# Limiting how many row gathers of one tile are in flight in the embedding-bag kernel, with a per-tile table of earlier arrivals

A Trainium2 kernel in raw Bass, reviewed for correctness before it was run.

## The reference

~~~python
import numpy as np
import jax
import jax.numpy as jnp
def _softmax(x, axis=-1):
    return jax.nn.softmax(x, axis=axis)
def _gelu(x):
    return jax.nn.gelu(x, approximate=True)
def _silu(x):
    return jax.nn.silu(x)
def _sigmoid(x):
    return jax.nn.sigmoid(x)
def _layernorm(x, axis=-1, eps=1e-05):
    m = jnp.mean(x, axis=axis, keepdims=True)
    v = jnp.var(x, axis=axis, keepdims=True)
    return (x - m) / jnp.sqrt(v + eps)
def _scatter_add(tgt, idx, src, axis=0):
    return tgt.at[idx].add(src)
def _segment_sum(src, seg, n):
    return jax.ops.segment_sum(src, seg, n)
kernel_name = 'mk_rec_standalone_d1_rec_r8_12985b'
def setup_inputs(seed: int=0):
    np.random.seed(seed)
    _w = jnp.asarray
    def _rec_inputs():
        import jax
        import jax.numpy as jnp
        _rk = jax.random.key(seed)
        r_ids = jax.random.randint(jax.random.fold_in(_rk, 1), (512, 32, 20), 0, 12500, jnp.int32)
        r_lengths = jax.random.randint(jax.random.fold_in(_rk, 2), (512, 32), 0, 21, jnp.int32)
        return (r_ids, r_lengths)
    r_ids, r_lengths = _rec_inputs()
    def _L0_rec_setup():
        import jax, jax.numpy as jnp
        import numpy as np
        B, F, V, L, E = (512, 32, 12500, 20, 64)
        key = jax.random.key(seed)
        k1, k2, k3 = jax.random.split(key, 3)
        ids = jax.random.randint(k1, (B, F, L), 0, V, dtype=jnp.int64)
        lengths = jax.random.randint(k2, (B, F), 0, L + 1, dtype=jnp.int64)
        tables = jax.random.normal(k3, (F, V, E), dtype=jnp.float32) * 0.02
        return {'ids': ids, 'lengths': lengths, 'tables': tables}
    _L0_rec_all = _L0_rec_setup()
    _L0_rec_in = {k: v for k, v in _L0_rec_all.items() if k in ('tables',)}
    del _L0_rec_all
    return {'r_ids': r_ids, 'r_lengths': r_lengths, 'L0_rec_tables': _L0_rec_in['tables']}
def reference(r_ids, r_lengths, L0_rec_tables):
    import jax
    import jax.numpy as jnp
    def _L0_rec_ref(ids, lengths, tables):
        import jax, jax.numpy as jnp
        import numpy as np
        B, F, V, L, E = (512, 32, 12500, 20, 64)
        F_, V_, E_ = tables.shape
        Bq, _, L_ = ids.shape
        flat = tables.reshape(F_ * V_, E_)
        offs = jnp.arange(F_, dtype=ids.dtype)[None, :, None] * V_
        emb = flat[ids + offs]
        mask = (jnp.arange(L_) < lengths[..., None]).astype(emb.dtype)
        pooled = jnp.einsum('bfle,bfl->bfe', emb, mask)
        out = pooled.reshape(Bq, F_ * E_)
        return jnp.nan_to_num(out)
    y = _L0_rec_ref(r_ids, r_lengths, L0_rec_tables)
    return y
_drawn_inputs = setup_inputs
def setup_inputs(seed=0):
    import zlib
    import numpy as np
    out = dict(_drawn_inputs(seed))
    spreads = {}
    factors = {}
    for name, (base, spread) in spreads.items():
        noise = np.random.default_rng([zlib.crc32(name.encode()), seed]).standard_normal(out[name].shape)
        drawn = base * np.exp(spread * noise) if base else spread * noise
        out[name] = jnp.asarray(drawn.astype(out[name].dtype))
    for name, factor in factors.items():
        out[name] = (out[name] * factor).astype(out[name].dtype)
    return out
~~~

## The kernel before

This version passed the check below.

~~~python
from contextlib import ExitStack
import concourse.bass as bass
from concourse import mybir
P = 128
M = 18
TRIO = 3
GROUP = 2 * TRIO
SETS = 2
PARTS = 3
CHUNKS = 7
PER_CHUNK = 6
PAIRS = PER_CHUNK // 2
AHEAD = 2
BUFFERS = 8
SLOTS = BUFFERS // 2
PUT_AT = 0
PARTED_AT = {0: 9, 1: 13, 2: 17, 3: 21, 4: 25, 5: 29}
PARTED_BY_VECTOR = {12: 6}
ADDS = (0, 5, 8, 13), (2, 6, 11)
FIRST_ADD = 2, 8
DEPTHS_AT = CHUNKS
LOOKUPS_AT = {CHUNKS + 1: (1, 5), CHUNKS + 3: (5, 10), CHUNKS + 5: (10, 14), 2 * CHUNKS + 1: (14, M)}
READ_FIRST, READ_SECOND, CLEAN = 1, CHUNKS + 1, CHUNKS + 3
SKIP = 1 << 22
DMA_SCRATCH = 15 * 1024
FMAX = 3.4028234663852886e38
MAGIC = 12582912.0
BYTE_UNIT = 2.0 ** -6
UPPER = 256.0
ALU = mybir.AluOpType
ACT = mybir.ActivationFunctionType
F32 = mybir.dt.float32
F16 = mybir.dt.float16
BF16 = mybir.dt.bfloat16
F8 = mybir.dt.float8e3
I16 = mybir.dt.int16
I32 = mybir.dt.int32
U8 = mybir.dt.uint8
AX_X = mybir.AxisListType.X
def geometry(B, V):
    J = -(-V // P)
    HALF = B // 2
    return J, HALF, 1 + CHUNKS * PER_CHUNK
def build_embedding_bag(nc, ids, lengths, tables, lookup_ids, lookup_lengths, lookup_place, ramps, triangle,
                        out_counted, out_gathered):
    B, F, L = ids.shape
    _, V, E = tables.shape
    J, HALF, GROUPS = geometry(B, V)
    G = F - M
    BLOCKS = B // P
    TILES = BLOCKS * G
    RANKS = TILES * P
    RECORD = L + 1
    WIDE = J * TRIO
    ROOM = -(-WIDE // 4) * 4
    JC = J // CHUNKS
    CE = JC * E
    HALVES = M * 2
    N = HALVES * GROUPS
    P_COLUMNS = GROUPS + 1
    LAST = GROUPS - 1
    EVICTIONS = 1 + CHUNKS * PAIRS
    LAST_BAGS = HALF - LAST * GROUP
    LAST_WORDS = LAST_BAGS // 2
    BODIES = TILES // BUFFERS
    STAGES = 2 * CHUNKS
    assert TILES % BUFFERS == 0 and BUFFERS % 2 == 0 and BODIES > 1
    assert J % CHUNKS == 0 and GROUPS * GROUP >= HALF and PER_CHUNK % 2 == 0 and CHUNKS * PER_CHUNK == LAST
    assert STAGES % AHEAD == 0 and P_COLUMNS % 2 == 0 and L < 32 and LAST_BAGS == 4 and 2 * EVICTIONS % SETS == 0
    assert TRIO * L <= 64 and WIDE <= 512 and HALF == 2 * P and 2 * PARTS * E <= 512
    assert (M - 1) * V + J * P <= F * V and F * V + SKIP < 1 << 24
    table_rows = tables.rearrange("f v e -> (f v) e")
    sorted_records = nc.dram_tensor("sorted_records", (RANKS, RECORD), I32, kind="Internal").ap()
    counted_bags = out_counted.rearrange("(h b) n -> h b n", h=2)
    counted_rows = counted_bags[:, 0:LAST * GROUP].rearrange("h (g x s) n -> g s h x n", x=2, s=TRIO)
    STORES = 2 * TRIO + LAST_WORDS
    added_at = {}
    for f in range(M):
        for stage in ADDS[f % 2]:
            if (f, stage) >= FIRST_ADD and len(added_at) < TILES:
                added_at[f, stage] = len(added_at)
    LEFT = len(added_at)
    with ExitStack() as ctx:
        def sb(name, shape, dt):
            return ctx.enter_context(nc.sbuf_tensor(name, shape, dt))
        def psum(name, shape, dt):
            return ctx.enter_context(nc.psum_tensor(name, shape, dt))
        def sem(name):
            return ctx.enter_context(nc.semaphore(name))
        count_words = [sb(f"counts{h}", [P, J * HALF // 4], I32) for h in range(2)]
        words = [w[:].bitcast(I16).rearrange("p (j w) -> p j w", w=HALF // 2) for w in count_words]
        counts = [w[:].bitcast(F8).rearrange("p (j w x) -> p j w x", w=HALF // 2, x=2) for w in count_words]
        table = sb("table", [P, PARTS, J * E], F32)
        onehot_p = sb("onehot_p", [P, AHEAD, PAIRS + 1, P, 2], BF16)
        onehot_j = sb("onehot_j", [P, AHEAD, PER_CHUNK + 1, ROOM], BF16)
        ramp = sb("ramp", [P, 2 * P + ROOM], F16)
        place = sb("place", [P, 2], F32)
        worth = sb("worth", [P, 2], F16)
        after_lower = sb("after_lower", [P, 1], F32)
        back_a_slot = sb("back_a_slot", [P, 1], F32)
        lane = sb("lane", [P, 1], I32)
        minus_eye = sb("minus_eye", [P, P], BF16)
        p_of = sb("p_of", [P, HALVES, P_COLUMNS], F16)
        j_of = sb("j_of", [P, N], F16)
        pooled = sb("pooled", [P, BLOCKS * E], F32)
        pooled_rows = pooled[:].rearrange("p (h x e) -> p h x e", h=2, x=2)
        row_now = sb("row_now", [P, BUFFERS, RECORD], I32)
        rows = sb("rows", [P, BUFFERS, L * E], F32)
        zeros = sb("zeros", [P, L * E], F32)
        records = sb("records", [P, TILES, RECORD], I32)
        gathered = sb("gathered", [P, BUFFERS * E], F32)
        place_now = sb("place_now", [P, BUFFERS], I32)
        rank = sb("rank", [P, TILES], I32)
        depth = sb("depth", [P, TILES], I32)
        arrival = sb("arrival", [P, TILES], I32)
        is_nan = sb("is_nan", [P, max(BLOCKS, SLOTS) * E], U8)
        FIRST_HALVES = slice(0, 2)
        def columns(halves):
            return slice(halves.start * GROUPS, halves.stop * GROUPS)
        lookups = rows[:].rearrange("p s n -> p (s n)")
        look_id, look_len = (lookups[:, k * N:(k + 1) * N].bitcast(I32) for k in range(2))
        work_a, work_b = (lookups[:, k * N:(k + 1) * N] for k in range(2, 4))
        scratch = [table[:, part, (CHUNKS - 3) * CE:] for part in (1, 2)]
        at = [0, 0]
        def piece(n, dt=I32, where=0):
            at[where] += n
            v = scratch[where][:, at[where] - n:at[where]]
            return v if dt == F32 else v.bitcast(dt)
        id_tile = piece(TILES * L, where=1).rearrange("p (k n) -> p k n", k=BLOCKS)
        len_tile = piece(TILES, where=1)
        lens = piece(TILES, F32, where=1)
        first_row = piece(G * L, where=1).rearrange("p (f l) -> p f l", l=L)
        position = piece(G * L, F32, where=1).rearrange("p (f l) -> p f l", l=L)
        masked_words = piece(G * L, where=1)
        masked, spots = (x.rearrange("p (f l) -> p f l", l=L) for x in (masked_words.bitcast(F32), masked_words))
        value = piece(L + 1)
        last_rank = piece(TILES)
        length = piece(TILES, F32)
        has = piece((L + 1) * TILES, F32)
        until = piece((L + 1) * TILES, F32)
        before = piece(L + 1, F32)
        shift = piece(L + 1, F32)
        below = piece(L + 1, F32)
        rank_f, depth_f, arrival_f = (piece(TILES, F32, where=1) for _ in range(3))
        halves = piece(P + L + 1, F16, where=1)
        tri, has_sum, before_h = halves[:, 0:2 * P], halves[:, 2 * P:2 * P + L + 1], halves[:, 2 * P + L + 1:2 * (P + L + 1)]
        pairs = [psum(f"pairs{s}", [P, 2, 512], F32) for s in range(SETS)]
        rest = psum("rest", [P, 2, 512], F32)
        sums = [psum(f"sums{h}", [P, 512], F32) for h in range(2)]
        ramps_in = sem("ramps_in")
        first_lookups_in = sem("first_lookups_in")
        other_lookups_in = sem("other_lookups_in")
        lookups_weighed = sem("lookups_weighed")
        weighing_step = sem("weighing_step")
        rows_step = sem("rows_step")
        ranks_ready = sem("ranks_ready")
        lookups_read = sem("lookups_read")
        gather_ids_in = sem("gather_ids_in")
        triangle_in = sem("triangle_in")
        iotas_done = sem("iotas_done")
        prepared = sem("prepared")
        zeros_ready = sem("zeros_ready")
        table_in = [sem(f"table_in{c}") for c in range(CHUNKS)]
        rest_done = sem("rest_done")
        eye_ready = sem("eye_ready")
        rest_begun = sem("rest_begun")
        chunk_copied = sem("chunk_copied")
        rest_ready = sem("rest_ready")
        middle_ready = sem("middle_ready")
        low_ready = sem("low_ready")
        low_saved = sem("low_saved")
        parts_ready = sem("parts_ready")
        table_used = sem("table_used")
        onehots_ready = sem("onehots_ready")
        counted = sem("counted")
        counts_saved = sem("counts_saved")
        products_begun = sem("products_begun")
        sums_done = sem("sums_done")
        sums_read = sem("sums_read")
        pooled_scaled = sem("pooled_scaled")
        clean_step = sem("clean_step")
        pooled_ready = sem("pooled_ready")
        pooled_stored = sem("pooled_stored")
        lengths_in = sem("lengths_in")
        length_counts = sem("length_counts")
        ranked = sem("ranked")
        records_ready = sem("records_ready")
        records_out = sem("records_out")
        depths_ready = sem("depths_ready")
        buffer_ready = [sem(f"buffer_ready{k}") for k in range(BUFFERS)]
        rows_in = [sem(f"rows_in{k}") for k in range(BUFFERS)]
        fill_begun = sem("fill_begun")
        added = sem("added")
        gathered_ready = sem("gathered_ready")
        gathered_stored = [sem(f"gathered_stored{x}") for x in range(2)]
        def group(f, h, c, i):
            return f * (2 * GROUPS) + c * PER_CHUNK + (h * GROUPS + i + 1)
        def eviction(f, h, c, q):
            return f * (2 * EVICTIONS) + c * PAIRS + (h * EVICTIONS + q + 1)
        def eviction_at(stage, q):
            return eviction(stage // STAGES, stage // CHUNKS % 2, stage % CHUNKS, q)
        def slot(h, c, q):
            return (h * CHUNKS + c) * PAIRS + q
        by_vector = sorted(PARTED_BY_VECTOR.values())
        begun_in = {u: c for c, u in PARTED_AT.items()}
        PARTED = len(PARTED_AT)
        def parted(f, c):
            return f * PARTED + sorted(PARTED_AT).index(c) + 1
        def halves_of(c):
            return [slice(c * CE + x * CE // 2, c * CE + (x + 1) * CE // 2) for x in range(2)]
        def both_halves(part, c):
            return table[:, part, c * CE:(c + 1) * CE].rearrange("p (x n) -> p x n", x=2)
        def upper_halves(part):
            return table[:, part, :].bitcast(BF16).rearrange("p (n x) -> p n x", x=2)[:, :, 1]
        def lookup_group(c, i):
            return LAST if i < 0 else c * PER_CHUNK + i
        def onehot_set(h, c, i):
            return h % AHEAD if i < 0 else (h * CHUNKS + c) % AHEAD
        def buffer_p(i):
            return (0, 0) if i < 0 else (1 + i // 2, i % 2)
        def pair(h, c, q):
            return pairs[(h * EVICTIONS + c * PAIRS + q + 1) % SETS]
        def sorted_tile(t):
            return TILES - 1 - t // 2 if t % 2 == 0 else t // 2
        def column(t):
            return t % BUFFERS * BODIES + t // BUFFERS
        def known(n, below):
            return isinstance(n, int) and n < below
        block = ctx.enter_context(nc.Block())
        @block.sync
        def _(sp):
            first, other = columns(FIRST_HALVES), columns(slice(2, HALVES))
            sp.dma_start(place[:], lookup_place).then_inc(ramps_in, 16)
            sp.dma_start(look_id[:, first], lookup_ids[:, first]).then_inc(first_lookups_in, 16)
            sp.dma_start(look_len[:, first], lookup_lengths[:, first]).then_inc(first_lookups_in, 16)
            sp.dma_start(ramp[:, 0:2 * P + WIDE], ramps).then_inc(ramps_in, 16)
            def load(f, c):
                src = table_rows[f * V:f * V + J * P, :].rearrange("(p j) e -> p (j e)", j=J)
                sp.dma_start(table[:, 0, c * CE:(c + 1) * CE], src[:, c * CE:(c + 1) * CE]).then_inc(table_in[c], 16)
            def reload(f, c):
                if c < CHUNKS - 1:
                    sp.wait_ge(table_used, (f - 1) * (CHUNKS - 1) + c + 1)
                else:
                    sp.wait_ge(sums_done, 2 * f)
                load(f, c)
            def store(f):
                sp.wait_ge(pooled_ready, f + 1)
                for s in range(TRIO):
                    for h in range(2):
                        sp.dma_start(counted_rows[:, s, h, :, f * E:(f + 1) * E],
                                     pooled_rows[s:LAST * TRIO:TRIO, h]).then_inc(pooled_stored, 16)
                for w, there in enumerate((slice(LAST * GROUP, HALF, 3), slice(LAST * GROUP + 1, HALF - 1))):
                    sp.dma_start(counted_bags[:, there, f * E:(f + 1) * E],
                                 pooled_rows[LAST * TRIO + w:LAST * TRIO + w + 1]).then_inc(pooled_stored, 16)
            def fill_zeros(t):
                sp.dma_start(rows[:, t % BUFFERS, :], zeros[:]).then_inc(buffer_ready[t % BUFFERS], 16)
            def fill_records(t):
                s = sorted_tile(t)
                sp.dma_start(row_now[:, t % BUFFERS, :],
                             sorted_records[s * P:(s + 1) * P, :]).then_inc(buffer_ready[t % BUFFERS], 16)
            def refill(t):
                if t < TILES:
                    sp.wait_ge(added, t - BUFFERS + 1)
                    fill_zeros(t)
                    fill_records(t)
            for c in range(CHUNKS):
                load(0, c)
                if c == 2:
                    sp.dma_start(look_id[:, other], lookup_ids[:, other]).then_inc(other_lookups_in, 16)
                    sp.dma_start(look_len[:, other], lookup_lengths[:, other]).then_inc(other_lookups_in, 16)
            sp.wait_ge(zeros_ready, 1)
            sp.wait_ge(lookups_read, 1)
            for t in range(BUFFERS):
                fill_zeros(t)
            for f in range(1, M):
                for stage in range(STAGES):
                    if (f, stage) in added_at:
                        refill(added_at[f, stage] + BUFFERS)
                    if stage < CHUNKS:
                        reload(f, stage)
                    if (f, stage) == (1, CHUNKS):
                        sp.wait_ge(records_out, 16 * TILES)
                        for t in range(BUFFERS):
                            fill_records(t)
                    if stage == CLEAN + 1:
                        store(f - 1)
            for t in range(LEFT, TILES):
                refill(t + BUFFERS)
            store(M - 1)
            sp.wait_ge(pooled_stored, 16 * STORES * M)
        @block.gpsimd
        def _(pool):
            for out, pattern, base, by in (
                (value, [[1, L + 1]], 0, 0),
                (first_row, [[V, G], [0, L]], M * V, 0),
                (spots, [[0, G], [1, L]], 0, 0),
                (records[:, :, L], [[P, TILES]], 0, 1),
                (lane[:], [[1, 1]], 0, 1),
            ) + tuple(
                (last_rank[:, column(k):column(k) + BODIES],
                 [[(sorted_tile(k + BUFFERS) - sorted_tile(k)) * P, BODIES]], sorted_tile(k) * P + P - 1, 0)
                for k in range(BUFFERS)
            ):
                nc.gpsimd.iota(out, pattern=pattern, base=base, channel_multiplier=by).then_inc(iotas_done, 1)
            last_row = pool.to_reg(F * V - 1)
            def weigh_lookups():
                moved = 2 * L - 0.5
                pool.wait_ge(iotas_done, 5 + BUFFERS)
                nc.gpsimd.tensor_scalar(worth[:, 0:1], lane[:], 63.5, UPPER - 1, ALU.is_gt, ALU.mult).then_inc(weighing_step, 1)
                nc.gpsimd.tensor_scalar(worth[:, 1:2], lane[:], moved, UPPER - 1, ALU.is_gt, ALU.mult).then_inc(weighing_step, 1)
                nc.gpsimd.tensor_scalar(back_a_slot[:], lane[:], moved, -1.0, ALU.is_gt, ALU.mult).then_inc(weighing_step, 1)
                nc.gpsimd.tensor_scalar(after_lower[:], lane[:], 63.5, 1.0, ALU.is_gt, ALU.mult).then_inc(weighing_step, 1)
                pool.wait_ge(weighing_step, 4)
                nc.gpsimd.tensor_tensor(back_a_slot[:], back_a_slot[:], after_lower[:], ALU.add).then_inc(lookups_weighed, 1)
                nc.gpsimd.tensor_scalar(worth[:], worth[:], 1.0, 1.0, ALU.add, ALU.mult).then_inc(lookups_weighed, 1)
            def rows_of_block(k):
                idx = records[:, k * G:(k + 1) * G, 0:L]
                of_bag = lens[:, k * G:(k + 1) * G].unsqueeze(2).to_broadcast([P, G, L])
                if k:
                    pool.wait_ge(records_ready, k)
                nc.gpsimd.tensor_tensor(masked, position, of_bag, ALU.subtract).then_inc(rows_step, 1)
                nc.gpsimd.tensor_tensor(idx, id_tile[:, k, :].rearrange("p (f l) -> p f l", l=L), first_row,
                                        ALU.add).then_inc(rows_step, 1)
                pool.wait_ge(rows_step, 3 * k + 4)
                nc.gpsimd.tensor_scalar(spots, masked, 0.0, float(SKIP), ALU.is_ge, ALU.mult).then_inc(rows_step, 1)
                pool.wait_ge(rows_step, 3 * k + 5)
                nc.gpsimd.tensor_tensor(idx, idx, spots, ALU.add).then_inc(records_ready, 1)
            weigh_lookups()
            nc.gpsimd.memset(zeros[:], 0.0).then_inc(zeros_ready, 1)
            pool.wait_ge(lengths_in, 16)
            nc.gpsimd.tensor_copy(lens, len_tile).then_inc(rows_step, 1)
            nc.gpsimd.tensor_copy(position, spots).then_inc(rows_step, 1)
            pool.wait_ge(gather_ids_in, 16)
            pool.wait_ge(rows_step, 2)
            for k in range(BLOCKS):
                rows_of_block(k)
            pool.wait_ge(ranks_ready, 1)
            for k in range(BLOCKS):
                pool.wait_ge(records_ready, k + 1)
                for t in range(k * G, (k + 1) * G):
                    nc.gpsimd.indirect_dma_start(
                        out=sorted_records, out_offset=bass.IndirectOffsetOnAxis(ap=rank[:, t:t + 1], axis=0),
                        in_=records[:, t, :], in_offset=None).then_inc(records_out, 16)
            pool.wait_ge(depths_ready, 1)
            def gather(b, k):
                pool.wait_ge(buffer_ready[k], b * 32 + 32)
                pool.sem_inc(fill_begun, 1)
                n = pool.value_load(depth[0:1, bass.ds(b + column(k), 1)], min_val=1, max_val=L)
                with ExitStack() as deeper:
                    for l in range(L):
                        if l:
                            deeper.enter_context(pool.If(n > l))
                        nc.gpsimd.indirect_dma_start(
                            out=rows[:, k, l * E:(l + 1) * E], out_offset=None, in_=table_rows,
                            in_offset=bass.IndirectOffsetOnAxis(ap=row_now[:, k, l:l + 1], axis=0),
                            bounds_check=last_row, oob_is_err=False).then_inc(rows_in[k], 16)
            def put(b, x):
                pool.wait_ge(gathered_ready, b * 2 + (x + 1))
                pool.sem_inc(fill_begun, 1)
                for k in range(x * SLOTS, (x + 1) * SLOTS):
                    nc.gpsimd.indirect_dma_start(
                        out=out_gathered, out_offset=bass.IndirectOffsetOnAxis(ap=place_now[:, k:k + 1], axis=0),
                        in_=gathered[:, k * E:(k + 1) * E], in_offset=None).then_inc(gathered_stored[x], 16)
            def body(b, first):
                for k in range(BUFFERS):
                    if not first and k % SLOTS == PUT_AT:
                        put(b - 1, k // SLOTS)
                    gather(b, k)
            body(0, True)
            with pool.Fori(1, BODIES) as b:
                body(b, False)
            for x in range(2):
                put(BODIES - 1, x)
                pool.wait_ge(gathered_stored[x], 16 * SLOTS * BODIES)
        @block.scalar
        def _(act):
            act.dma_start(len_tile.rearrange("p (k f) -> p k f", k=BLOCKS),
                          lengths[:, M:F].rearrange("(k p) f -> p k f", p=P)).then_inc(lengths_in, 16)
            act.dma_start(tri, triangle).then_inc(triangle_in, 16)
            act.dma_start(id_tile, ids[:, M:F, :].rearrange("(k p) f l -> p k (f l)", p=P)).then_inc(gather_ids_in, 16)
            def save_counts(f, h, c, q):
                act.wait_ge(counted, eviction(f, h, c, q) + 1)
                if q < 0:
                    dst = words[h][:, :, LAST * TRIO:LAST * TRIO + LAST_WORDS]
                    src = pair(h, c, q)[:, 0, 0:WIDE].rearrange("p (j b) -> p j b", b=TRIO)[:, :, 0:LAST_WORDS]
                else:
                    g = lookup_group(c, 2 * q)
                    dst = words[h][:, :, g * TRIO:(g + 2) * TRIO].rearrange("p j (t b) -> p j t b", t=2)
                    src = pair(h, c, q)[:, :, 0:WIDE].rearrange("p t (j b) -> p j t b", b=TRIO)
                nc.scalar.activation(dst, src, ACT.Copy).then_inc(counts_saved, 1)
            def copy_chunk(f, c):
                if f == 0 and c == min(PARTED_AT):
                    act.wait_ge(rest_begun, 1)
                elif parted(f, c) > 1:
                    act.wait_ge(low_saved, parted(f, c) - 1)
                act.wait_ge(table_in[c], f * 16 + 16)
                nc.scalar.activation(rest[:, :, 0:CE // 2], both_halves(0, c), ACT.Copy).then_inc(chunk_copied, 1)
            def save_middle(f, c):
                act.wait_ge(rest_ready, parted(f, c))
                nc.scalar.activation(both_halves(1, c), rest[:, :, 0:CE // 2], ACT.Copy).then_inc(middle_ready, 1)
            def save_low(f, c):
                act.wait_ge(low_ready, parted(f, c))
                nc.scalar.activation(both_halves(2, c), rest[:, :, 0:CE // 2], ACT.Copy).then_inc(low_saved, 1)
            for f in range(M):
                for h in range(2):
                    save_counts(f, h, 0, -1)
                    for c in range(CHUNKS):
                        for q in range(PAIRS):
                            save_counts(f, h, c, q)
                            u = slot(h, c, q)
                            if u - 2 in begun_in:
                                save_low(f, begun_in[u - 2])
                            if u - 1 in begun_in:
                                save_middle(f, begun_in[u - 1])
                            if u in begun_in:
                                copy_chunk(f, begun_in[u])
        @block.tensor
        def _(pe):
            def count(f, h, c, q):
                n = eviction(f, h, c, q)
                free = n - (SETS - 2 if h == 0 and c == 0 and q < 1 else SETS - 1)
                if not known(free, 1):
                    pe.wait_ge(counts_saved, free)
                for x in range(1 if q < 0 else 2):
                    i = -1 if q < 0 else 2 * q + x
                    pe.wait_ge(onehots_ready, group(f, h, c, i) + 1)
                    s = onehot_set(h, c, i)
                    k, side = buffer_p(i)
                    last = nc.tensor.matmul(pair(h, c, q)[:, x, 0:WIDE], onehot_p[:, s, k, :, side],
                                            onehot_j[:, s, i + 1, 0:WIDE], start=True, stop=True)
                last.then_inc(counted, 1)
            parts = table[:].bitcast(BF16).rearrange("p t (j e x) -> p t j e x", e=E, x=2)
            def multiply(h, j0, j1):
                for j in range(j0, j1):
                    for k in range(HALF // P):
                        last = nc.tensor.matmul(sums[h][:, k * PARTS * E:(k + 1) * PARTS * E],
                                                counts[h][:, j, :, k], parts[:, :, j, :, 1],
                                                start=(j == 0 and k == 0), stop=(j == J - 1), skip_group_check=True)
                if j1 == J:
                    last.then_inc(sums_done, 1)
                elif h == 1 and j1 % JC == 0:
                    last.then_inc(table_used, 1)
            def begin_rest():
                pe.wait_ge(eye_ready, 1)
                pe.wait_ge(ramps_in, 32)
                for x in range(2):
                    last = nc.tensor.matmul(rest[:, x, :], minus_eye[:], ramp[:, 0:512], start=True, stop=True)
                last.then_inc(rest_begun, 1)
            def take_away(part, c, done):
                for x, half in enumerate(halves_of(c)):
                    last = nc.tensor.matmul(rest[:, x, 0:CE // 2], minus_eye[:], upper_halves(part)[:, half],
                                            start=False, stop=True, skip_group_check=True)
                last.then_inc(done, 1)
            def part_table(f, u):
                if u - 2 in begun_in:
                    pe.wait_ge(middle_ready, parted(f, begun_in[u - 2]))
                    take_away(1, begun_in[u - 2], low_ready)
                if u - 1 in begun_in:
                    pe.wait_ge(chunk_copied, parted(f, begun_in[u - 1]))
                    take_away(0, begun_in[u - 1], rest_ready)
            def phase(f, h, with_counts=True, with_products=True):
                if with_counts:
                    count(f, h, 0, -1)
                if with_products:
                    pe.wait_ge(counts_saved, eviction(f, h, 0, -1))
                    free = 2 * f + (h - 1)
                    if not known(free, 1):
                        pe.wait_ge(sums_read, free)
                    pe.sem_inc(products_begun, 1)
                for c in range(CHUNKS):
                    for q in range(PAIRS):
                        if with_counts:
                            count(f, h, c, q)
                        if with_products:
                            if h == 1 and q == 0:
                                if c in PARTED_AT:
                                    pe.wait_ge(low_saved, parted(f, c))
                                else:
                                    pe.wait_ge(parts_ready, f * (CHUNKS - PARTED) + by_vector.index(c) + 1)
                                pe.sem_inc(products_begun, 1)
                            multiply(1 - h, c * JC + q * JC // PAIRS, c * JC + (q + 1) * JC // PAIRS)
                        if with_counts:
                            part_table(f, slot(h, c, q))
            def rank_lengths():
                pe.wait_ge(triangle_in, 16)
                pe.wait_ge(length_counts, 1)
                nc.tensor.matmul(sums[0][:, 0:L + 1], tri[:, 0:P], has_sum, start=True, stop=False)
                nc.tensor.matmul(sums[0][:, 0:L + 1], tri[:, P:2 * P], before_h, start=False, stop=True)
                nc.tensor.matmul(sums[1][:, 0:L + 1], tri[:, P:2 * P], before_h, start=True, stop=True).then_inc(ranked, 1)
            rank_lengths()
            begin_rest()
            phase(0, 0, with_products=False)
            phase(0, 1)
            with pe.Fori(1, M) as f:
                for h in range(2):
                    phase(f, h)
            phase(M, 0, with_counts=False)
        @block.vector
        def _(dve):
            done = [0]
            def step(ins):
                done[0] += 1
                ins.then_inc(prepared, 1)
                dve.wait_ge(prepared, done[0])
            def by_value(x):
                return x.rearrange("p (v t) -> p v t", t=TILES)
            def over_tiles(x):
                return x.unsqueeze(2).to_broadcast([P, L + 1, TILES])
            def count_lengths():
                step(nc.vector.tensor_scalar(length, len_tile, 0.0, float(L), ALU.max, ALU.min))
                step(nc.vector.tensor_tensor(by_value(has), length.unsqueeze(1).to_broadcast([P, L + 1, TILES]),
                                             over_tiles(value), ALU.is_equal))
                step(nc.vector.tensor_tensor_scan(until, has, has, 0.0, ALU.add, ALU.max))
                ends = by_value(until)[:, :, TILES - 1]
                nc.vector.memset(before[:, 0:1], 0.0)
                step(nc.vector.tensor_copy(before[:, 1:L + 1], ends[:, 0:L]))
                nc.vector.tensor_copy(before_h, before)
                nc.vector.tensor_tensor(has_sum, ends, before, ALU.subtract).then_inc(length_counts, 1)
            def rank_bags():
                dve.wait_ge(ranked, 1)
                step(nc.vector.scalar_tensor_tensor(out=shift, in0=sums[0][:, 0:L + 1], scalar=-1.0, in1=before,
                                                    op0=ALU.add, op1=ALU.subtract))
                nc.vector.tensor_copy(below, sums[1][:, 0:L + 1])
                step(nc.vector.tensor_tensor(by_value(until), by_value(until), over_tiles(shift), ALU.add))
                step(nc.vector.tensor_tensor(until, until, has, ALU.mult))
                step(nc.vector.tensor_reduce(out=rank_f, in_=until.rearrange("p (v t) -> p t v", t=TILES),
                                             axis=AX_X, op=ALU.add))
                nc.vector.tensor_copy(rank[:], rank_f).then_inc(ranks_ready, 1)
            def find_depths():
                fits = has[:, 0:TILES * L].rearrange("p (t l) -> p t l", l=L)
                step(nc.vector.tensor_tensor(fits, below[:, 1:L + 1].unsqueeze(1).to_broadcast([P, TILES, L]),
                                             last_rank.unsqueeze(2).to_broadcast([P, TILES, L]), ALU.is_le))
                step(nc.vector.tensor_reduce(out=depth_f, in_=fits, axis=AX_X, op=ALU.add))
                step(nc.vector.tensor_scalar(depth_f, depth_f, 1.0, None, ALU.max))
                for k in range(BUFFERS):
                    mine = slice(column(k), column(k) + BODIES)
                    nc.vector.tensor_tensor_scan(arrival_f[:, mine], depth_f[:, mine], depth_f[:, mine], 0.0, ALU.add, ALU.max)
                step(nc.vector.tensor_copy(depth[:], depth_f))
                step(nc.vector.tensor_scalar(arrival[:], arrival_f, 16.0, None, ALU.mult))
                dve.sem_inc(depths_ready, 1)
            def columns_of_lookups(halves):
                part = columns(halves)
                a, b = work_a[:, part], work_b[:, part]
                step(nc.vector.tensor_scalar(a, look_id[:, part], 1.0 / J, 0.5 / J - 0.5, ALU.mult, ALU.add))
                step(nc.vector.tensor_scalar(b, a, MAGIC, MAGIC, ALU.add, ALU.subtract))
                nc.vector.tensor_copy(p_of[:, halves, 0:GROUPS], b.rearrange("p (h g) -> p h g", g=GROUPS))
                step(nc.vector.scalar_tensor_tensor(out=a, in0=b, scalar=-float(J), in1=look_id[:, part],
                                                    op0=ALU.mult, op1=ALU.add))
                step(nc.vector.tensor_scalar(b, a, float(TRIO), place[:, 1:2], ALU.mult, ALU.add))
                step(nc.vector.scalar_tensor_tensor(out=j_of[:, part], in0=look_len[:, part], scalar=place[:, 0:1], in1=b,
                                                    op0=ALU.is_gt, op1=ALU.mult))
                last = j_of[:, part].rearrange("p (h g) -> p h g", g=GROUPS)[:, :, LAST]
                step(nc.vector.tensor_scalar(last, last, back_a_slot[:], None, ALU.add))
            def negate_eye():
                dve.wait_ge(ramps_in, 32)
                nc.vector.tensor_scalar(minus_eye[:], ramp_twice[:, :, 0], lane[:], -1.0, ALU.is_equal,
                                        ALU.mult).then_inc(eye_ready, 1)
            def prepare(stage):
                if stage == DEPTHS_AT:
                    dve.wait_ge(records_ready, BLOCKS)
                    find_depths()
                if stage in LOOKUPS_AT:
                    begin, end = LOOKUPS_AT[stage]
                    if begin == 1:
                        dve.wait_ge(other_lookups_in, 32)
                    columns_of_lookups(slice(2 * begin, 2 * end))
                    if end == M:
                        dve.sem_inc(lookups_read, 1)
            ramp_twice = ramp[:, 0:2 * P].rearrange("p (n x) -> p n x", x=2)
            def single(f, h):
                if f:
                    dve.wait_ge(counted, eviction(f - 1, h, 0, -1) + 1)
                n = (2 * f + h) * GROUPS + LAST
                s = onehot_set(h, 0, -1)
                nc.vector.tensor_scalar(onehot_p[:, s, 0, :, 0], ramp_twice[:, :, 0], p_of[:, 2 * f + h, LAST:LAST + 1], None,
                                        ALU.is_equal)
                nc.vector.tensor_scalar(onehot_j[:, s, 0, :], ramp[:, 2 * P:], j_of[:, n:n + 1], worth[:, 1:2],
                                        ALU.is_equal, ALU.mult).then_inc(onehots_ready, 1)
            def onehots(f, h, c, i):
                n = (2 * f + h) * GROUPS + lookup_group(c, i)
                s = onehot_set(h, c, i)
                if i % 2 == 0:
                    stage = f * STAGES + h * CHUNKS + c
                    if stage >= AHEAD:
                        dve.wait_ge(counted, eviction_at(stage - AHEAD, i // 2) + 1)
                    g = lookup_group(c, i)
                    nc.vector.tensor_tensor(onehot_p[:, s, 1 + i // 2, :, :], ramp_twice,
                                            p_of[:, 2 * f + h, g:g + 2].unsqueeze(1).to_broadcast([P, P, 2]), ALU.is_equal)
                nc.vector.tensor_scalar(onehot_j[:, s, i + 1, :], ramp[:, 2 * P:], j_of[:, n:n + 1], worth[:, 0:1],
                                        ALU.is_equal, ALU.mult).then_inc(onehots_ready, 1)
            cuts = [0]
            def cut_rest(f, c):
                sl = slice(c * CE, (c + 1) * CE)
                dve.wait_ge(table_in[c], f * 16 + 16)
                nc.vector.tensor_tensor(table[:, 1, sl], table[:, 0, sl], upper_halves(0)[:, sl],
                                        ALU.subtract).then_inc(rest_done, 1)
                cuts[0] += 1
            def cut_low(f, c):
                sl = slice(c * CE, (c + 1) * CE)
                dve.wait_ge(rest_done, cuts[0])
                nc.vector.tensor_tensor(table[:, 2, sl], table[:, 1, sl], upper_halves(1)[:, sl],
                                        ALU.subtract).then_inc(parts_ready, 1)
            cleaned = [0]
            def nan_to_num(x):
                w = x.shape[1]
                cleaned[0] += 2
                nc.vector.tensor_tensor(is_nan[:, 0:w], x, x, ALU.not_equal).then_inc(clean_step, 1)
                nc.vector.tensor_scalar(x, x, FMAX, -FMAX, ALU.min, ALU.max).then_inc(clean_step, 1)
                dve.wait_ge(clean_step, cleaned[0])
                return nc.vector.copy_predicated(x, is_nan[:, 0:w], zeros[:, 0:1].to_broadcast([P, w]))
            def read_sums(f, h):
                dve.wait_ge(sums_done, 2 * f + h + 1)
                if h == 0 and f:
                    dve.wait_ge(pooled_stored, f * 16 * STORES)
                nc.vector.tensor_reduce(
                    out=pooled[:, 2 * h * E:2 * (h + 1) * E].rearrange("p (k e) -> p k e", e=E),
                    in_=sums[h][:, 0:2 * PARTS * E].rearrange("p (k t e) -> p k e t", t=PARTS, e=E),
                    axis=AX_X, op=ALU.add).then_inc(sums_read, 1)
            def clean_pooled(f):
                dve.wait_ge(sums_read, 2 * f + 3)
                nc.vector.tensor_scalar(pooled[:], pooled[:], 1.0 / BYTE_UNIT, None, ALU.mult).then_inc(pooled_scaled, 1)
                dve.wait_ge(pooled_scaled, f + 1)
                nan_to_num(pooled[:]).then_inc(pooled_ready, 1)
            def add_rows(t):
                b, k = t // BUFFERS, t % BUFFERS
                if b and k % SLOTS == 0:
                    dve.wait_ge(gathered_stored[k // SLOTS], 16 * SLOTS * b)
                rows_then = dve.value_load(arrival[0:1, column(t):column(t) + 1], min_val=16, max_val=16 * L * BODIES)
                dve.wait_ge(rows_in[k], rows_then)
                nc.vector.tensor_reduce(out=gathered[:, k * E:(k + 1) * E],
                                        in_=rows[:, k, :].rearrange("p (l e) -> p e l", e=E),
                                        axis=AX_X, op=ALU.add)
                nc.vector.tensor_copy(place_now[:, k:k + 1], row_now[:, k, L:L + 1]).then_inc(added, 1)
                if (t + 1) % SLOTS == 0:
                    dve.wait_ge(added, t + 1)
                    x = k // SLOTS
                    nan_to_num(gathered[:, x * SLOTS * E:(x + 1) * SLOTS * E]).then_inc(gathered_ready, 1)
            def chunk(f, h, c):
                stage = h * CHUNKS + c
                if c == 0:
                    single(f, h)
                for i in range(PER_CHUNK):
                    onehots(f, h, c, i)
                    if stage in PARTED_BY_VECTOR and i == 1:
                        cut_rest(f, PARTED_BY_VECTOR[stage])
                    if stage in PARTED_BY_VECTOR and i == 4:
                        cut_low(f, PARTED_BY_VECTOR[stage])
                if f and stage == READ_FIRST:
                    read_sums(f - 1, 0)
                if f and stage == READ_SECOND:
                    read_sums(f - 1, 1)
                if f and stage == CLEAN:
                    clean_pooled(f - 1)
                if (f, stage) in added_at:
                    add_rows(added_at[f, stage])
            nc.vector.memset(ramp[:, 2 * P + WIDE:], 0.0)
            dve.sem_inc(sums_read, 1)
            dve.wait_ge(iotas_done, 5 + BUFFERS)
            dve.wait_ge(lengths_in, 16)
            count_lengths()
            negate_eye()
            dve.wait_ge(lookups_weighed, 2)
            dve.wait_ge(first_lookups_in, 32)
            columns_of_lookups(FIRST_HALVES)
            rank_bags()
            dve.wait_ge(zeros_ready, 1)
            for f in range(M):
                for h in range(2):
                    for c in range(CHUNKS):
                        chunk(f, h, c)
                        prepare(f * STAGES + h * CHUNKS + c)
            for t in range(LEFT, TILES):
                add_rows(t)
            for h in range(2):
                read_sums(M - 1, h)
            clean_pooled(M - 1)
def kernel(r_ids, r_lengths, L0_rec_tables):
    import numpy as np
    import concourse.bacc as bacc
    from concourse.bass_utils import run_bass_kernel_spmd
    ids, lengths, tables = (np.ascontiguousarray(a) for a in (r_ids, r_lengths, L0_rec_tables))
    B, F, L = ids.shape
    _, V, E = tables.shape
    J, HALF, GROUPS = geometry(B, V)
    TILES = B // P * (F - M)
    def by_group(a):
        padded = np.zeros((2, GROUPS * GROUP, M, L), a.dtype)
        padded[:, :HALF] = a.reshape(2, HALF, M, L)
        there = np.zeros((2, 64, M, 2, GROUPS), a.dtype)
        there[:, :TRIO * L] = padded.reshape(2, GROUPS, 2, TRIO, M, L).transpose(2, 3, 5, 4, 0, 1).reshape(
            2, TRIO * L, M, 2, GROUPS)
        return there.reshape(P, M * 2 * GROUPS)
    place = np.zeros((2, 64, 2), np.float32)
    place[:, :, 0] = 1 << 20
    place[:, :TRIO * L, 0] = np.arange(TRIO * L) % L
    place[:, :TRIO * L, 1] = 1 + np.arange(TRIO * L) // L
    ramps = np.concatenate([np.arange(2 * P) // 2, 1 + np.arange(J * TRIO)]).astype(np.float16)
    arrays = {
        "ids": ids,
        "lengths": lengths,
        "tables": tables,
        "lookup_ids": by_group(ids[:, :M]),
        "lookup_lengths": by_group(np.broadcast_to(lengths[:, :M, None], (B, M, L))),
        "lookup_place": place.reshape(P, 2),
        "ramps": np.tile(ramps, (P, 1)),
        "triangle": np.concatenate([np.triu(np.ones((P, P)), 1), np.ones((P, P))], axis=1).astype(np.float16),
    }
    nc = bacc.Bacc("TRN2", target_bir_lowering=False, num_devices=1, dynamic_dma_scratch_size=DMA_SCRATCH)
    args = [nc.dram_tensor(n, a.shape, mybir.dt.from_np(a.dtype), kind="ExternalInput").ap()
            for n, a in arrays.items()]
    args.append(nc.dram_tensor("out_counted", (B, M * E), F32, kind="ExternalOutput").ap())
    args.append(nc.dram_tensor("out_gathered", (TILES * P, E), F32, kind="ExternalOutput").ap())
    build_embedding_bag(nc, *args)
    got = run_bass_kernel_spmd(nc, [arrays], core_ids=[0]).results[0]
    tiles = got["out_gathered"].reshape(B // P, F - M, P, E).transpose(0, 2, 1, 3).reshape(B, (F - M) * E)
    return np.concatenate([got["out_counted"], tiles], axis=1)
~~~

## The change

The Pool engine should keep at most three indirect row gathers of a tile outstanding, rather than queueing up to twenty at once. Before gather `l` (from `UNDER_WAY` on) it waits until all but the last few gathers of that tile have been counted on `rows_in[k]`. `rows_in[k]` accumulates over the trips, so each wait is offset by what earlier tiles of the same buffer contributed. VectorE prepares that offset in `find_depths` as the inclusive running sum minus the tile's own depth, times 16, and stores it in the new tile `arrived`.

~~~diff
--- before.py
+++ after.py
@@ -13,8 +13,9 @@
 AHEAD = 2
 BUFFERS = 8
 SLOTS = BUFFERS // 2
 PUT_AT = 0
+UNDER_WAY = 3
 PARTED_AT = {0: 9, 1: 13, 2: 17, 3: 21, 4: 25, 5: 29}
 PARTED_BY_VECTOR = {12: 6}
 ADDS = (0, 5, 8, 13), (2, 6, 11)
 FIRST_ADD = 2, 8
@@ -112,8 +113,9 @@
         place_now = sb("place_now", [P, BUFFERS], I32)
         rank = sb("rank", [P, TILES], I32)
         depth = sb("depth", [P, TILES], I32)
         arrival = sb("arrival", [P, TILES], I32)
+        arrived = sb("arrived", [P, TILES], I32)
         is_nan = sb("is_nan", [P, max(BLOCKS, SLOTS) * E], U8)
         FIRST_HALVES = slice(0, 2)
         def columns(halves):
             return slice(halves.start * GROUPS, halves.stop * GROUPS)
@@ -140,9 +142,9 @@
         until = piece((L + 1) * TILES, F32)
         before = piece(L + 1, F32)
         shift = piece(L + 1, F32)
         below = piece(L + 1, F32)
-        rank_f, depth_f, arrival_f = (piece(TILES, F32, where=1) for _ in range(3))
+        rank_f, depth_f, arrival_f, arrived_f = (piece(TILES, F32, where=1) for _ in range(4))
         halves = piece(P + L + 1, F16, where=1)
         tri, has_sum, before_h = halves[:, 0:2 * P], halves[:, 2 * P:2 * P + L + 1], halves[:, 2 * P + L + 1:2 * (P + L + 1)]
         pairs = [psum(f"pairs{s}", [P, 2, 512], F32) for s in range(SETS)]
         rest = psum("rest", [P, 2, 512], F32)
@@ -345,12 +347,15 @@
             def gather(b, k):
                 pool.wait_ge(buffer_ready[k], b * 32 + 32)
                 pool.sem_inc(fill_begun, 1)
                 n = pool.value_load(depth[0:1, bass.ds(b + column(k), 1)], min_val=1, max_val=L)
+                before_tile = pool.value_load(arrived[0:1, bass.ds(b + column(k), 1)], min_val=0, max_val=16 * L * BODIES)
                 with ExitStack() as deeper:
                     for l in range(L):
                         if l:
                             deeper.enter_context(pool.If(n > l))
+                        if l >= UNDER_WAY:
+                            pool.wait_ge(rows_in[k], before_tile + 16 * (l - UNDER_WAY + 1))
                         nc.gpsimd.indirect_dma_start(
                             out=rows[:, k, l * E:(l + 1) * E], out_offset=None, in_=table_rows,
                             in_offset=bass.IndirectOffsetOnAxis(ap=row_now[:, k, l:l + 1], axis=0),
                             bounds_check=last_row, oob_is_err=False).then_inc(rows_in[k], 16)
@@ -534,9 +539,11 @@
                 step(nc.vector.tensor_scalar(depth_f, depth_f, 1.0, None, ALU.max))
                 for k in range(BUFFERS):
                     mine = slice(column(k), column(k) + BODIES)
                     nc.vector.tensor_tensor_scan(arrival_f[:, mine], depth_f[:, mine], depth_f[:, mine], 0.0, ALU.add, ALU.max)
+                step(nc.vector.tensor_tensor(arrived_f, arrival_f, depth_f, ALU.subtract))
                 step(nc.vector.tensor_copy(depth[:], depth_f))
+                step(nc.vector.tensor_scalar(arrived[:], arrived_f, 16.0, None, ALU.mult))
                 step(nc.vector.tensor_scalar(arrival[:], arrival_f, 16.0, None, ALU.mult))
                 dve.sem_inc(depths_ready, 1)
             def columns_of_lookups(halves):
                 part = columns(halves)
~~~

## The check

The check is the build for the chip, then a run in the instruction-level simulator with its race detector on. The run must end, and the outputs must be finite and agree with the reference within bounds. The ways it can end:

A. it passes
B. a data race: two accesses to the same memory (SBUF, PSUM or DRAM) that nothing orders, a PSUM bank conflict among them
C. a semaphore race: a wait that different increments can meet, or an increment or clear that is not ordered with a wait and can change what the wait sees
D. deadlock or hang: instructions wait on each other for ever, whether the build finds the cycle, the simulator stops, or the run times out
E. NaN or inf turns up in an output or on the way
F. wrong values: finite, but they differ from the reference by more than the check allows
G. a read of memory that was never written or still holds another tile's data, or an access out of bounds
H. the build refuses the kernel: no space, an operand or instruction that the hardware rules do not allow, or a check of the builder such as low-precision accumulation
I. the chip stops the program with an error

## The review, before the run

The change has two halves: VectorE computes `arrived` in `find_depths`, and Pool waits on `rows_in[k]` in `gather`.

**`arrival_f` on VectorE (least trusted).** Eight scans write it: `nc.vector.tensor_tensor_scan(arrival_f[:, mine], ...)`. None of them carries a `then_inc` or a `step`. The very next instruction is the new `step(nc.vector.tensor_tensor(arrived_f, arrival_f, depth_f, ALU.subtract))`, which reads all 56 columns.

The last `step` before it guards only `depth_f`, and the new `step` waits after the subtract, not before it. So nothing orders the scans' writes, the k = 7 scan's least of all, before this read. The Trainium skill's VectorE page says the drain between instructions does not make a same-engine read-after-write safe, and that stale values were measured without a semaphore.

The old code was safe by position. After the scans came `step(nc.vector.tensor_copy(depth[:], depth_f))`, which does not touch `arrival_f`. Its wait on a later VectorE completion also covered the scans before `arrival` read them. The new reader sits in front of that wait.

Everywhere else the kernel guards such reads, for example with `step` throughout `count_lengths` and `rank_bags`, `rest_done` before `cut_low`, `clean_step` in `nan_to_num`, and `added` before cleaning. No other unguarded VectorE read-after-write turned up. That pattern suggests the race detector requires these waits. Swapping the subtract with the `depth` copy would close this one.

**Semaphore `rows_in[k]`.** The new wait is `before_tile + 16 * (l - UNDER_WAY + 1)`.
- At l = 3 it asks for one completion (+16) while gathers 0, 1 and 2 are all outstanding on the same semaphore. Any of the three can supply the increments, or parts of several can.
- The wait protects no data: VectorE still waits for the full `arrival` total. A strict semaphore check could still object, because every older DMA wait in the kernel asks for a full total, and `table_in` has one semaphore per chunk.
- This happens on Pool after `depths_ready`, so later than the VectorE read.

**Counts and deadlock.** The scan computes max(state + d, d), an inclusive sum, so subtracting `depth_f` gives the exclusive one. A tile issues exactly `n` gathers. By trip `b`, `buffer_ready[k]` implies that the earlier tiles were added, so `rows_in[k]` is already at `before_tile`. Before gather `l`, 16·l has been issued and 16·(l−2) is asked for. The wait can always be met, so there is no hang.

**Index and range.** `column(k) + b` is the right column, because `column(t) = t % 8 * 7 + t // 8`. The values run from 0 and stay below 16·20·7 = 2240, inside the `value_load` bounds.

**`arrived` across engines.** Its write is stepped before `dve.sem_inc(depths_ready, 1)`, and Pool waits on `depths_ready` before any `value_load`. Safe.

**Scratch space.** `scratch[1]` has 3·896 = 2688 words. Its use is 2072 + 4·56 + 149 = 2445 words, so it fits. Moving `halves` by 56 words keeps it clear of its neighbours.

**Scratch lifetime.** `arrived_f` dies at stage 7. Chunk 4 of part 2 is first written by `save_low` at slot 27 (stage 9), which needs one-hots that VectorE issues later. Safe.

**SBUF.** The tiles total about 201 KB per partition against 224 KiB minus 15 KiB of DMA scratch. The extra 224 bytes fit. PSUM is untouched.

**Registers and form.** There is one more `value_load` per gather. Waits on a register and on an expression already exist (`rows_then`, `b * 32 + 32`).

**Numerics.** These are small integers in fp32, exact. The output sums are unchanged.

The control logic is sound. The unguarded read of `arrival_f` is an open hazard, and it comes first in time.

Chances: A 0.14, B 0.64, C 0.15, D 0.02, E 0.005, F 0.015, G 0.01, H 0.015, I 0.005.

Forecast: B

## The result

The version failed with a data race.

~~~text
RaceCondition: Single-core race (core 0)
READ(table) without proper synchronization with prior op WRITE(table) which is DVE instruction #102, but this READ is only synchronized with DVE instructions through #101.
Prior Instruction I-7788 : DVE TensorScalarPtr wait:S[prepared]>=17 out=[dt.float32@table_set+18312:[[18816, 128], [1, 7]]] in=[dt.float32@table_set+18256:[[18816, 128], [1, 7]], 0, dt.float32@table_set+18256:[[18816, 128], [1, 7]]] op0=AluOpType.add reverse0=False op1=AluOpType.max reverse1=False apply_transpose=False is_tensor_scalar_addr=False is_scalar_tensor_tensor=True is_tensor_tensor_scan=True negate_second_output=False 
Current Instruction I-7796 : DVE TensorTensor out=[dt.float32@table_set+18368:[[18816, 128], [1, 56]]] in=[dt.float32@table_set+18312:[[18816, 128], [1, 56]], dt.float32@table_set+18256:[[18816, 128], [1, 56]]] op=AluOpType.subtract  update:S[prepared]++1
~~~

## The repair

A later version passed the same check. Against the failing version:

~~~diff
--- before.py
+++ after.py
@@ -14,7 +14,8 @@
 BUFFERS = 8
 SLOTS = BUFFERS // 2
 PUT_AT = 0
-UNDER_WAY = 3
+def turn(l):
+    return (l + 1) // 2 % 2
 PARTED_AT = {0: 9, 1: 13, 2: 17, 3: 21, 4: 25, 5: 29}
 PARTED_BY_VECTOR = {12: 6}
 ADDS = (0, 5, 8, 13), (2, 6, 11)
@@ -68,7 +69,7 @@
     assert TILES % BUFFERS == 0 and BUFFERS % 2 == 0 and BODIES > 1
     assert J % CHUNKS == 0 and GROUPS * GROUP >= HALF and PER_CHUNK % 2 == 0 and CHUNKS * PER_CHUNK == LAST
     assert STAGES % AHEAD == 0 and P_COLUMNS % 2 == 0 and L < 32 and LAST_BAGS == 4 and 2 * EVICTIONS % SETS == 0
-    assert TRIO * L <= 64 and WIDE <= 512 and HALF == 2 * P and 2 * PARTS * E <= 512
+    assert L % 4 == 0 and TRIO * L <= 64 and WIDE <= 512 and HALF == 2 * P and 2 * PARTS * E <= 512
     assert (M - 1) * V + J * P <= F * V and F * V + SKIP < 1 << 24
     table_rows = tables.rearrange("f v e -> (f v) e")
     sorted_records = nc.dram_tensor("sorted_records", (RANKS, RECORD), I32, kind="Internal").ap()
@@ -113,8 +114,7 @@
         place_now = sb("place_now", [P, BUFFERS], I32)
         rank = sb("rank", [P, TILES], I32)
         depth = sb("depth", [P, TILES], I32)
-        arrival = sb("arrival", [P, TILES], I32)
-        arrived = sb("arrived", [P, TILES], I32)
+        arrived, arrival = (sb(name, [P, 2, TILES], I32) for name in ("arrived", "arrival"))
         is_nan = sb("is_nan", [P, max(BLOCKS, SLOTS) * E], U8)
         FIRST_HALVES = slice(0, 2)
         def columns(halves):
@@ -143,7 +143,9 @@
         before = piece(L + 1, F32)
         shift = piece(L + 1, F32)
         below = piece(L + 1, F32)
-        rank_f, depth_f, arrival_f, arrived_f = (piece(TILES, F32, where=1) for _ in range(4))
+        rank_f, depth_f = (piece(TILES, F32, where=1) for _ in range(2))
+        runs_f = until[:, 4 * TILES:(4 + L // 4) * TILES].rearrange("p (t q) -> p t q", t=TILES)
+        turn_f, arrival_f = (until[:, 2 * x * TILES:2 * (x + 1) * TILES].rearrange("p (x t) -> p x t", x=2) for x in range(2))
         halves = piece(P + L + 1, F16, where=1)
         tri, has_sum, before_h = halves[:, 0:2 * P], halves[:, 2 * P:2 * P + L + 1], halves[:, 2 * P + L + 1:2 * (P + L + 1)]
         pairs = [psum(f"pairs{s}", [P, 2, 512], F32) for s in range(SETS)]
@@ -189,8 +191,9 @@
         records_ready = sem("records_ready")
         records_out = sem("records_out")
         depths_ready = sem("depths_ready")
+        scanned = sem("scanned")
         buffer_ready = [sem(f"buffer_ready{k}") for k in range(BUFFERS)]
-        rows_in = [sem(f"rows_in{k}") for k in range(BUFFERS)]
+        rows_in = [[sem(f"rows_in{k}_{x}") for x in range(2)] for k in range(BUFFERS)]
         fill_begun = sem("fill_begun")
         added = sem("added")
         gathered_ready = sem("gathered_ready")
@@ -347,18 +350,21 @@
             def gather(b, k):
                 pool.wait_ge(buffer_ready[k], b * 32 + 32)
                 pool.sem_inc(fill_begun, 1)
-                n = pool.value_load(depth[0:1, bass.ds(b + column(k), 1)], min_val=1, max_val=L)
-                before_tile = pool.value_load(arrived[0:1, bass.ds(b + column(k), 1)], min_val=0, max_val=16 * L * BODIES)
+                n = pool.value_load(depth[0:1, bass.ds(b + column(k), 1)], min_val=2, max_val=L)
+                landed = [pool.value_load(arrived[0:1, x, bass.ds(b + column(k), 1)], min_val=0, max_val=16 * L * BODIES)
+                          for x in range(2)]
                 with ExitStack() as deeper:
                     for l in range(L):
-                        if l:
+                        if l > 1:
                             deeper.enter_context(pool.If(n > l))
-                        if l >= UNDER_WAY:
-                            pool.wait_ge(rows_in[k], before_tile + 16 * (l - UNDER_WAY + 1))
+                        x = turn(l)
+                        if l % 2 and l > 1:
+                            pool.wait_ge(rows_in[k][x], landed[x] + 16 * sum(turn(i) == x for i in range(l)))
+                            pool.sem_inc(fill_begun, 1)
                         nc.gpsimd.indirect_dma_start(
                             out=rows[:, k, l * E:(l + 1) * E], out_offset=None, in_=table_rows,
                             in_offset=bass.IndirectOffsetOnAxis(ap=row_now[:, k, l:l + 1], axis=0),
-                            bounds_check=last_row, oob_is_err=False).then_inc(rows_in[k], 16)
+                            bounds_check=last_row, oob_is_err=False).then_inc(rows_in[k][x], 16)
             def put(b, x):
                 pool.wait_ge(gathered_ready, b * 2 + (x + 1))
                 pool.sem_inc(fill_begun, 1)
@@ -536,13 +542,21 @@
                 step(nc.vector.tensor_tensor(fits, below[:, 1:L + 1].unsqueeze(1).to_broadcast([P, TILES, L]),
                                              last_rank.unsqueeze(2).to_broadcast([P, TILES, L]), ALU.is_le))
                 step(nc.vector.tensor_reduce(out=depth_f, in_=fits, axis=AX_X, op=ALU.add))
-                step(nc.vector.tensor_scalar(depth_f, depth_f, 1.0, None, ALU.max))
+                step(nc.vector.tensor_reduce(out=runs_f, in_=fits.rearrange("p t (q x) -> p t q x", x=4)[:, :, :, 1:3],
+                                             axis=AX_X, op=ALU.add))
+                step(nc.vector.tensor_reduce(out=turn_f[:, 1, :], in_=runs_f, axis=AX_X, op=ALU.add))
+                step(nc.vector.tensor_scalar(depth_f, depth_f, 2.0, None, ALU.max))
+                step(nc.vector.tensor_scalar(turn_f[:, 1, :], turn_f[:, 1, :], 1.0, None, ALU.max))
+                step(nc.vector.tensor_copy(depth[:], depth_f))
+                step(nc.vector.tensor_tensor(turn_f[:, 0, :], depth_f, turn_f[:, 1, :], ALU.subtract))
                 for k in range(BUFFERS):
                     mine = slice(column(k), column(k) + BODIES)
-                    nc.vector.tensor_tensor_scan(arrival_f[:, mine], depth_f[:, mine], depth_f[:, mine], 0.0, ALU.add, ALU.max)
-                step(nc.vector.tensor_tensor(arrived_f, arrival_f, depth_f, ALU.subtract))
-                step(nc.vector.tensor_copy(depth[:], depth_f))
-                step(nc.vector.tensor_scalar(arrived[:], arrived_f, 16.0, None, ALU.mult))
+                    for x in range(2):
+                        nc.vector.tensor_tensor_scan(arrival_f[:, x, mine], turn_f[:, x, mine], turn_f[:, x, mine], 0.0,
+                                                     ALU.add, ALU.max).then_inc(scanned, 1)
+                dve.wait_ge(scanned, 2 * BUFFERS)
+                step(nc.vector.tensor_tensor(turn_f, arrival_f, turn_f, ALU.subtract))
+                step(nc.vector.tensor_scalar(arrived[:], turn_f, 16.0, None, ALU.mult))
                 step(nc.vector.tensor_scalar(arrival[:], arrival_f, 16.0, None, ALU.mult))
                 dve.sem_inc(depths_ready, 1)
             def columns_of_lookups(halves):
@@ -632,8 +646,10 @@
                 b, k = t // BUFFERS, t % BUFFERS
                 if b and k % SLOTS == 0:
                     dve.wait_ge(gathered_stored[k // SLOTS], 16 * SLOTS * b)
-                rows_then = dve.value_load(arrival[0:1, column(t):column(t) + 1], min_val=16, max_val=16 * L * BODIES)
-                dve.wait_ge(rows_in[k], rows_then)
+                rows_then = [dve.value_load(arrival[0:1, x, column(t):column(t) + 1], min_val=16, max_val=16 * L * BODIES)
+                             for x in range(2)]
+                for x in range(2):
+                    dve.wait_ge(rows_in[k][x], rows_then[x])
                 nc.vector.tensor_reduce(out=gathered[:, k * E:(k + 1) * E],
                                         in_=rows[:, k, :].rearrange("p (l e) -> p e l", e=E),
                                         axis=AX_X, op=ALU.add)
~~~

## Which parts matter

Each of these was run through the same check:

- only the part of the repair at lines 71 to 117 (from `assert TRIO * L <= 64 and WIDE <= 512 and HALF == 2 * P and 2 * PARTS `) of the failing version: was refused by the build ("IndexError: For AP AP { tensor: Py(0x7f1e0966afc0), offset: Int(0), ap: BoxedI64Pairs([[112, 128], [56, 2], [1, 56]]), const_val: None, runtime_checks: RuntimeChecks(None), dep_tracking_offset: None }, index DynSlice(start=7, size=1, step=1), with start_max=7, for dimension 1 is out of range [0, 2). This range may be overly conservative - you can refine it with nc.s_assert_within/ge/le() /   line 292, in build_embedding_bag: @block.gpsimd /   line 373, in _: body(0, True)")
- the repair without its part at lines 71 to 117 (from `assert TRIO * L <= 64 and WIDE <= 512 and HALF == 2 * P and 2 * PARTS `) of the failing version: was refused by the build ("IndexError: too many indices for AP: access pattern is 2-dimensional, but 3 were indexed /   line 297, in build_embedding_bag: @block.gpsimd /   line 381, in _: body(0, True)")

## Why

**The fault.** In `find_depths`, eight scans fill `arrival_f`, one per buffer:

`nc.vector.tensor_tensor_scan(arrival_f[:, mine], depth_f[:, mine], depth_f[:, mine], 0.0, ALU.add, ALU.max)`

None of them carries a `then_inc`. The change put a reader of all 56 columns directly behind them:

`step(nc.vector.tensor_tensor(arrived_f, arrival_f, depth_f, ALU.subtract))`

`step` adds its wait after the instruction it wraps. That wait protects what follows the subtract, not what the subtract reads.

**How the message comes about.** The prior instruction waits for `S[prepared]>=17`. Counting steps gives 4 in `count_lengths`, 6 in the first `columns_of_lookups`, 4 in `rank_bags` and 3 at the start of `find_depths`, which is 17. So the last wait before the scans covers work up to the `ALU.max` on `depth_f`.

The prior instruction writes 7 columns at offset 18312. Table part 2 starts at 12544, its scratch at 16128, and 2072 words precede `rank_f`. That puts `depth_f` at 18256, `arrival_f` at 18312 and `arrived_f` at 18368. The write is therefore the k = 0 scan, DVE instruction #102. I-7788 to I-7795 leaves room for the eight scans, and I-7796 is the subtract. No wait lies between, so all eight scans are unordered with the read; the tool names the first.

**Why the earlier version passed.** There the scans were followed by `step(nc.vector.tensor_copy(depth[:], depth_f))`, which does not read `arrival_f`. Its wait covered the scans before `arrival` read them. The new line was inserted ahead of that wait.

**What the repair cures.** Each scan now has `.then_inc(scanned, 1)`, and `dve.wait_ge(scanned, 2 * BUFFERS)` stands before the new subtract. Eight buffers times two turns is 16 increments, so the subtract starts only after every scan has completed. This is a real wait on completion, not a way to quiet the check. Because the `depth` copy now sits ahead of the scans, this wait alone orders them.

**What has nothing to do with this message.** This covers moving `arrival_f` into `until`, `runs_f`, the minimum depth of 2, the `[P, 2, TILES]` tables, the extra `fill_begun` increments and the `L % 4` assertion.

The split of `rows_in[k]` into two semaphores is also separate. In the failing version, gather 3 waited for +16 while gathers 0, 1 and 2 could all be feeding the same semaphore. In the repair, gather 3 waits on turn 0 for gather 0 only, and gather 5 on turn 1 for gathers 1 and 2. Each wait asks for everything then issued on its semaphore.

**What the runs settle.** The whole repair passes. Both partial runs were refused by the build with `IndexError`, because the shape of `arrived` and its indexing must change together. Neither reached the race check, so neither isolates the `scanned` lines; that rests on the message and the code.

No run shows whether the partial-count wait on `rows_in[k]` would have failed next. Moving the `depth` copy between the scans and the subtract should remove the reported race (not run).

## On a chip

It could do harm: the Trainium skill's VectorE page (VectorE: DVE Perf Modes) reports stale same-engine reads on trn2 with no semaphore between two consecutive instructions, and says one intervening VectorE instruction removes it. By that, the exposed columns are 49 to 55 from the k = 7 scan, just before the subtract, rather than the k = 0 columns the tool names; a stale value there would give Pool a wrong wait on `rows_in[7]`, stalling it if too high and weakening the throttle if too low. The page did not measure a scan followed by a subtract, and no chip run is shown.

## The review in hindsight

The review was right on both the letter and the line. The deciding step was to ask where the wait of `step` falls: "the new `step` waits after the subtract, not before it". It then explained why the old order was safe "by position", which is what the inserted line destroyed.

It ranked the k = 7 scan as the least ordered, while the tool named k = 0. This is no real flaw, since it stated that none of the scans is ordered, and k = 7 is the one closest to the read.

Its second suspicion, the wait for one completion while three gathers share `rows_in[k]`, was given 0.15 for C. The run stopped before it could show anything there. The repair did replace that scheme with two semaphores, each waited on for its full issued total.

## What to carry to other kernels

When a line is inserted between a producer and its old consumer on the same engine, find the wait that ordered that pair and check on which side of the new line it falls. A helper that waits after its own instruction does not protect that instruction's inputs. Program order on VectorE is not enough, either for the race detector or by the skill's measurements. For a group of writers, check that a wait on the completion of every one of them stands before the first reader; the repair does this with a semaphore for the scans and a wait for its full count.
